# A change to a kernel

A Trainium2 kernel in raw Bass. Each change is traced through the code before it is run; then its result is given, and at the end why.

## The inputs

From the reference program:

~~~python
kernel_name = 'mk_flamingo_gated_d1_seqx_r4_635fb9'
~~~

The reference program's inputs, by name, type and shape:

~~~text
x: float32 [32, 128, 512]
ctx_512: float32 [32, 128, 128]
g_xattn: float32 [1]
g_ffn: float32 [1]
L0_xattn_Wq: float32 [2048, 512]
L0_xattn_w_kc_q: float32 [16, 128, 384]
L0_xattn_w_kc_kv: float32 [16, 128, 128]
L0_xattn_W_qr: float32 [16, 384, 64]
L0_xattn_W_kr: float32 [16, 128, 64]
L0_xattn_Wo: float32 [512, 2048]
L0_ffn_router: float32 [512, 8]
L0_ffn_w_up_gate: float32 [8, 512, 704]
L0_ffn_w_down: float32 [8, 352, 512]
L0_ffn_shared_w_up_gate: float32 [512, 2816]
L0_ffn_shared_w_down: float32 [1408, 512]
~~~

## The kernel

This version passes the check below. Parts that the changes do not touch are left out, as marked.

~~~python
from contextlib import ExitStack
import concourse.bass as bass
from concourse import mybir
F32 = mybir.dt.float32
BF16 = mybir.dt.bfloat16
I32 = mybir.dt.int32
F16 = mybir.dt.float16
ALU = mybir.AluOpType
ACT = mybir.ActivationFunctionType
AX = mybir.AxisListType
P = 128
NB = 32
S = 128
D = 512
KT = D // P
H = 16
R = 64
DQ = 384
NPAIR = H // 2
UPB = 4
NU = NB * UPB
NG = NB // 2
# ... lines 23 to 25 left out
E = 8
I = 352
CAP = 1280
J = 1408
JT = J // P
# ... lines 31 to 33 left out
IW = [P, P, I - 2 * P]
XW = KT * 2 * I + IT * D
XPIECE = XW // 4
TPX = CAP // P
NS = E * TPX
IP = IT * P
TOKEN_MID = NB * S // 2
HI, LO = 0, 1
PASSES = ((HI, HI), (HI, LO), (LO, HI))
# ... lines 43 to 49 stand in the diff
        def sem(name):
            return ctx.enter_context(nc.semaphore(name))
        def bank(name):
# ... lines 53 to 56 left out
        def words(n):
            at = taken[0]
            taken[0] += (n + 7) // 8 * 8
            assert taken[0] <= ARENA, taken[0]
# ... lines 61 to 67 stand in the diff
        gate_sb = words(2)
        tanh_sb = words(2)
        route_sb = words(2 * P + E + P)
# ... lines 71 to 73 left out
        logits = words(NB * E).rearrange("p (b e) -> p b e", e=E)
# ... lines 75 to 85 left out
        k_region = words(2 * NPAIR * 512)
# ... lines 87 to 111 left out
        pT = [halves(k_region[:, 5120 + i * 512:5632 + i * 512]).rearrange("p (l n) -> p l n", l=2) for i in range(4)]
# ... lines 113 to 115 left out
        x_ln = words(2 * D).rearrange("p (b n) -> p b n", b=2)
        xn1_rows = [halves(words(D)).rearrange("p (l n) -> p l n", l=2) for _ in range(2)]
        x1_region = words(2 * D)
        x1 = [r[:, i * D:(i + 1) * D] for r in (x1_region, k_region[:, 7168:8192]) for i in range(2)]
# ... lines 120 to 126 stand in the diff
        shifted = words(4)
        rstd = words(4)
        newton = words(4)
        work_region = arena[:, work_at:taken[0]]
        stage = words(2 * H * (D // 2 + 32))
# ... lines 132 to 150 left out
        def reuse(n, r=1):
            at = used[r]
# ... lines 153 to 161 left out
        either = reuse(8 * D)
# ... lines 163 to 184 left out
        o_bank = [bank("o0"), bank("o1")]
        p_bank = bank("p_bank")
        m_bank = bank("m_bank")
# ... lines 188 to 199 left out
        const_in, table_in = sem("const_in"), sem("table_in")
# ... lines 201 to 213 left out
        xn2_out = [sem("xn2_out0"), sem("xn2_out1")]
        scored, maxed, exped, inverted, normed = (sem("scored"), sem("maxed"), sem("exped"), sem("inverted"),
                                                  sem("normed"))
        share_hi, share_lo, pT_in = sem("share_hi"), sem("share_lo"), [sem(f"pT_in{i}") for i in range(4)]
        ct_mm, ct_hi, ct_lo = sem("ct_mm"), sem("ct_hi"), sem("ct_lo")
# ... lines 219 to 225 stand in the diff
        stat1, stat2 = sem("stat1"), sem("stat2")
        rsqrt_step, xn1_ready, xn2_ready = sem("rsqrt_step"), sem("xn1_ready"), sem("xn2_ready")
# ... lines 228 to 243 left out
        turn_begun, pad_zero = sem("turn_begun"), sem("pad_zero")
# ... lines 245 to 250 left out
        def wait(eng, s, c, per, it):
            if it is None:
                if c > 0:
                    eng.wait_ge(s, c)
            else:
                assert c > 0
                eng.wait_ge(s, it * per + c)
        def at(c, per, it):
            return c if it is None else it * per + c
        def run_steps(eng, step, last=LAST_STEP):
            for k in range(-12, LOOP_STEP):
                step(k, None)
            with eng.Fori(0, LOOPS) as it:
                for k in range(LOOP_STEP, LOOP_STEP + BODY):
                    step(k, it)
            for k in range(LOOP_STEP + BODY * LOOPS, last + 1):
                step(k, None)
        def within(i, n):
            return 0 <= i < n
# ... lines 270 to 279 left out
        def run_experts(eng, step, first=0, last=NS + 3):
# ... lines 281 to 295 left out
        def _(sp):
            def step(k, it):
                m = k % 8
                u = k + 3
                if within(u, NU):
                    wait(sp, share_lo, u + 1, 16, it)
                    if it is not None:
                        sp.sem_inc(turn_begun, 1)
                    sp.dma_start_transpose(pT[u % 4].rearrange("p l (h n) -> p (l h) n", h=4),
                                           share[u % 2].rearrange("p l n -> p (l n)")).then_inc(pT_in[u % 4], 16)
                if m == 1:
                    g = (k + 23) // 8
                    if within(g, NG):
                        wait(sp, ropeT_step, 5 * g, 10, it)
                        sp.dma_start(kvT_raw, kv_t[at(g, 2, it)]).then_inc(kvt_in, 16)
                if m == 5:
                    g = (k + 11) // 8
                    if within(g, NG):
                        wait(sp, ropeN_step, 6 * g, 12, it)
                        sp.dma_start(kvN_raw, kv_n[at(g, 2, it)]).then_inc(kvn_in, 16)
                if k % 4 == 0 and within(k // 4 - 1, NB):
                    b = k // 4 - 1
                    wait(sp, x1_done, b + 1, 4, it)
                    sp.dma_start(x1_d[at(b, 4, it)], x1[b % 4]).then_inc(x1_out[b % 2], 16)
                if m == 3:
                    g = k // 8 + 2
                    if within(g, NG):
                        for s in range(2):
                            wait(sp, xn1_lo, 2 * g + s + 1, 4, it)
                            if it is not None:
                                sp.sem_inc(turn_begun, 1)
# ... lines 327 to 329 left out
                if m == 4:
                    g = k // 8 + 3
# ... lines 332 to 361 stand in the diff
            def load_xs(g, it, parts=range(4)):
                for i in parts:
                    sp.dma_start_transpose(xs[g % 2].rearrange("p l t n -> p (l t) n")[:, :, i * S:(i + 1) * S],
                                           xn2_g[at(g, 2, it), i * S:(i + 1) * S]).then_inc(xs_in[g % 2], 16)
            wo_h = Wo_t.rearrange("(h k) n -> h k n", h=H)
            def load_m(h):
                wait(sp, mf_lo, h - 3, 0, None)
                sp.dma_start(mf_ring[:, h % 4, 0:D], wo_h[h]).then_inc(wo_in[h % 4], 16)
                sp.dma_start(mf_ring[:, h % 4, D:], w_kv[h]).then_inc(wo_in[h % 4], 16)
            def load_wsh(n):
                sp.wait_ge(m_mm, H)
                wait(sp, wsh_lo, n - 2, 0, None)
                sp.dma_start(wsh_raw[:, n % 3, :], w_shared[n // 2, :, (n % 2) * PIECE:(n % 2 + 1) * PIECE])\
                    .then_inc(wsh_in[n % 3], 16)
            def load_wx(n, it):
                wait(sp, wx_lo, n - 1, 8, it)
                sp.dma_start(wx_raw[:, n % 2, :], w_x[at(n // 4, 2, it), n % 4]).then_inc(wx_in[n % 2], 16)
            w_x = w_expert.rearrange("e p (r n) -> e r p n", r=4)
            w_qk4 = w_qk.rearrange("(t p) (c n) -> c p t n", t=3, c=4)
            W_qr4 = W_qr.rearrange("(t p) (c n) -> c p t n", t=3, c=4)
# ... lines 382 to 385 left out
            load_a(0)
# ... lines 387 to 393 stand in the diff
            Wq_h = Wq.rearrange("(h k) d -> k h d", h=H)
# ... lines 395 to 397 left out
            sp.dma_start(kr_stage, W_kr).then_inc(kr_in, 16)
            sp.dma_start(route_sb, route_const).then_inc(const_in, 16)
            sp.dma_start(token_sb, token_ids).then_inc(const_in, 16)
            sp.dma_start(gate_sb, gates).then_inc(const_in, 16)
            sp.dma_start(router_sb, router.rearrange("(t p) e -> p t e", t=KT)).then_inc(const_in, 16)
            for h in range(4):
                load_m(h)
            for k in range(-21, -12):
                step(k, None)
            for h in range(4, 8):
                load_m(h)
            run_steps(sp, step, NU - 2)
            sp.wait_ge(scored, NU // 2)
            for p in range(2):
                sp.wait_ge(xn2_out[p], 16 * 2)
# ... lines 413 to 424 stand in the diff
            for t in range(4):
# ... lines 426 to 431 left out
            xrow_v = xrow_d.rearrange("(e c p) d -> e c p d", e=E, p=P)
            def expert_step(k, it):
# ... lines 434 to 437 left out
                if within(i, NS):
                    wait(sp, xg_in[i % 4], 16 * (i // 4 + 1), 80, it)
                    if it is not None:
                        sp.sem_inc(turn_begun, 1)
# ... lines 442 to 444 left out
                if within(i, NS):
                    wait(sp, xo_up, i + 1, 20, it)
                    sp.dma_start(xrow_v[at(i // TPX, 2, it), i % TPX], xo[:, i % 4, :]).then_inc(xo_out[i % 4], 16)
                i = k - 1
                if within(i, NS):
                    wait(sp, xhl, i + 1, 20, it)
                    if it is not None:
                        sp.sem_inc(turn_begun, 1)
# ... lines 453 to 499 left out
        def _(pe):
            def step(k, it):
                m = k % 8
                u = k
                if within(u, NU):
# ... lines 505 to 511 left out
                    for h in range(4):
                        for a, w in PASSES:
                            mm = pe.matmul(o_bank[b % 2][:, :], lhsT=cT[u % 2][:, a, h, :], rhs=M_w[:, w, head_of(hg, h), :],
# ... lines 515 to 519 left out
                if within(u, NU):
# ... lines 521 to 525 left out
                    for n, (a, w) in enumerate(PASSES):
                        mm = pe.matmul(ctx_bank[u % 2][:, :], lhsT=kvN[g % 2][:, a, b % 2, :], rhs=pT[u % 4][:, w, :],
# ... lines 528 to 530 left out
                if within(u, NU) and u % 2 == 0:
# ... lines 532 to 535 left out
                    for i in range(4):
                        mp = 2 * hg + i
                        for n, (a, w) in enumerate(PASSES):
                            for s in range(2):
                                rows = slice(s * R, (s + 1) * R)
                                mm = pe.matmul(score_bank[s][:, i * S:(i + 1) * S], lhsT=qT[g % 2][rows, a, mp, cols],
                                               rhs=kT[g % 2][rows, w, mp, cols], start=(n == 0), stop=(n == 2))
                    mm.then_inc(scored, 1)
                q = k + 12
                if within(q, 8 * NG):
# ... lines 546 to 555 left out
                    for half in range(2):
# ... lines 557 to 559 left out
                        if j % 2 == 0:
                            for n in range(3 * KT):
                                t, (a, w) = n // 3, PASSES[n % 3]
                                mm = pe.matmul(o, lhsT=B_w[:, a, t, cols], rhs=xT1[g % 2][:, w, t, :],
                                               start=(n == 0), stop=(n == 3 * KT - 1))
                        else:
                            for n, (a, w) in enumerate(PASSES):
                                mm = pe.matmul(o, lhsT=Kr_w[:, a, cols], rhs=kvT[g % 2][:, w, :],
                                               start=(n == 0), stop=(n == 2))
                    mm.then_inc(pr_mm, 1)
                if -12 <= k < -4:
                    fuse_m(2 * (k + 12))
# ... lines 572 to 591 stand in the diff
                    pe.wait_ge(b_lo, 5 + h)
                else:
                    pe.wait_ge(m_lo, h - 1)
                for n, (a, w) in enumerate(PASSES):
                    mm = pe.matmul(o_bank[h % 2][:, :], lhsT=mf_w[:, h % 4, a, D:], rhs=mf_w[:, h % 4, w, 0:D],
                                   start=(n == 0), stop=(n == 2))
                mm.then_inc(m_mm, 1)
            for half in range(2):
                for h in range(8):
                    if h % 4 == 0:
                        pe.wait_ge(wa_in[2 * half + h // 4], 32)
                    for t in range(3):
# ... lines 604 to 610 stand in the diff
                half, t = n // KT, n % KT
                if n in (0, 3):
# ... lines 613 to 618 left out
                for h in range(8):
                    for i, (a, w) in enumerate(PASSES):
                        mm = pe.matmul(ab_bank[(n + 2) % 4][:, h * R:(h + 1) * R],
                                       lhsT=Wq_w[half][:, a, h, t * P:(t + 1) * P], rhs=A_w[:, w, 8 * half + h, :],
                                       start=(i == 0), stop=(i == 2))
                mm.then_inc(b_mm, 1)
            pe.wait_ge(const_in, 64)
            def gate_up(v, it, parts=(0, 1)):
                g, m = v // JT, v % JT
                wait(pe, h_mul, v - 1, 22, it)
                if m == 0:
                    wait(pe, xs_in[g % 2], 64 * (g // 2 + 1), 64, it)
                if g == 0:
                    pe.wait_ge(wsh_lo, 2 * (m + 1))
                for c in parts:
                    dst = (gate_bank, up_bank)[c][v % 2]
                    for n in range(3 * KT):
                        t, (a, w) = n // 3, PASSES[n % 3]
                        col = t * 2 * P + c * P
                        mm = pe.matmul(dst[:, :], lhsT=wsh[m][:, a, col:col + P], rhs=xs[g % 2][:, w, t, :],
                                       start=(n == 0), stop=(n == 3 * KT - 1))
                if 1 in parts:
                    mm.then_inc(gu_mm, 1)
            def down(v, it):
                g, m = v // JT, v % JT
                wait(pe, h_lo, v + 1, 22, it)
                for t in range(4):
                    if m == 0 and v > 0:
                        wait(pe, y_done, 4 * g - 3 + t, 8, it)
                    for n, (a, w) in enumerate(PASSES):
                        mm = pe.matmul(acc_bank[t][:, :], lhsT=hsh[v % 2][:, a, t * P:(t + 1) * P],
                                       rhs=wsh[m][:, w, KT * 2 * P:], start=(m == 0 and n == 0),
                                       stop=(m == JT - 1 and n == 2))
                    if v == 8 * JT - 1:
                        mm.then_inc(acc_mm, 1)
                if m == JT - 1 and v < 8 * JT - 1:
                    mm.then_inc(acc_mm, 1)
# ... lines 656 to 671 stand in the diff
                    pe.wait_ge(h_mul, 3)
                    pe.matmul(gate_bank[0][:, 0:N8], lhsT=route_sb[:, 0:P], rhs=mask32, start=True, stop=True)
# ... lines 674 to 677 left out
                if v == 14:
                    pe.wait_ge(h_mul, 13)
                    pe.wait_ge(onehots, 8)
                    for n in range(2 * NB):
                        mm = pe.matmul(gate_bank[0][:, 0:NS], lhsT=low_is[:, n // NB, n % NB, :],
                                       rhs=high_is[:, n // NB, n % NB, :], start=(n == 0), stop=(n == 2 * NB - 1))
# ... lines 684 to 692 stand in the diff
            down(21, None)
            pe.wait_ge(h_mul, 22)
# ... lines 695 to 700 left out
            def expert_gate_up(i, it):
# ... lines 702 to 706 left out
                for c, (banks, done) in enumerate(((gate_bank, xgate_mm), (up_bank, xup_mm))):
                    for n in range(3 * KT):
                        t, (a, w) = n // 3, PASSES[n % 3]
                        col = t * 2 * I + c * I
                        mm = pe.matmul(banks[i % 2][:, 0:I], lhsT=xgT[i % 4][:, a, t, :],
                                       rhs=wx[e % 2][:, w, col:col + I], start=(n == 0), stop=(n == 3 * KT - 1))
                    mm.then_inc(done, 1)
            def expert_down(i, it):
# ... lines 715 to 717 left out
                for j in range(IT):
                    for n, (a, w) in enumerate(PASSES):
                        col = KT * 2 * I + j * D
                        mm = pe.matmul(xd_bank[i % 2][:, :], lhsT=hxT[i % 4][0:IW[j], a, j, :],
                                       rhs=wx[e % 2][0:IW[j], w, col:col + D], start=(j == 0 and n == 0),
                                       stop=(j == IT - 1 and n == 2))
                mm.then_inc(xd_mm, 1)
# ... lines 725 to 738 left out
        def _(act):
            def step(k, it):
                m = k % 8
                u = k + 4
                if within(u, NU):
                    wait(act, normed, u + 1, 16, it)
                    wait(act, pT_in[(u - 2) % 4], 16 * ((u - 2) // 4 + 1), 64, it)
# ... lines 746 to 751 stand in the diff
                    for s in range(2):
                        wait(act, xn1_ready, 2 * g + s + 1, 4, it)
                        act.copy(xn1_rows[s][:, HI, :], x_ln[:, s, :]).then_inc(xn1_hi, 1)
                if k % 2 == 1:
                    exps(k + 6, it)
                u = k + 2
                if within(u, NU):
                    wait(act, ct_mm, u + 1, 16, it)
                    act.copy(cT[u % 2][:, HI].rearrange("p h n -> p (h n)"), ctx_bank[u % 2][:, :]).then_inc(ct_hi, 1)
                if k % 2 == 0:
                    exps(k + 6, it)
                upper_piece(k + 12, it)
                if -12 <= k < -4:
                    for h in (2 * (k + 12), 2 * (k + 12) + 1):
                        act.wait_ge(m_mm, h + 1)
                        act.copy(M_w[:, HI, h, :], o_bank[h % 2][:, :]).then_inc(m_hi, 1)
# ... lines 768 to 785 stand in the diff
                if within(u, NU):
                    wait(act, maxed, u + 1, 16, it)
                    for h in range(4):
                        mm = act.activation(prob[:, u % 4, h, :], score_bank[u % 2][:, h * S:(h + 1) * S], ACT.Exp,
                                            bias=neg_max[:, u % 4, h:h + 1], accum_out=den[:, u % 4, h:h + 1])
                    mm.then_inc(exped, 1)
            def upper_mf(h):
                act.wait_ge(wo_in[h % 4], 32 * (h // 4 + 1))
                wait(act, m_mm, h - 3, 0, None)
                act.copy(mf_w[:, h % 4, HI, :], mf_ring[:, h % 4, :]).then_inc(mf_hi, 1)
# ... lines 796 to 809 left out
            def split_wx(n, it):
# ... lines 811 to 814 left out
                act.copy(wx[e % 2][:, HI, r * XPIECE:(r + 1) * XPIECE], wx_raw[:, n % 2, :]).then_inc(wx_hi, 1)
# ... lines 816 to 819 left out
            def upper_wq(h):
                if h % 4 == 0:
                    act.wait_ge(wq_in[h // 4], 16)
                act.copy(Wq_w[h // 8][:, HI, h % 8, :], Wq_sb[:, h, :]).then_inc(wq_hi, 1)
# ... lines 824 to 840 left out
            act.copy(Kr_w[:, HI, :], kr_stage).then_inc(kr_hi, 1)
            act.wait_ge(const_in, 64)
            act.activation(tanh_sb, gate_sb, ACT.Tanh).then_inc(tanh_done, 1)
            for n in range(4, 8):
                upper_b(n)
# ... lines 846 to 855 stand in the diff
                if v == 4:
                    act.wait_ge(ranked, 1)
                    act.copy(rt_rank, gate_bank[0][:, 0:N8])
                    act.copy(rt_count, gate_bank[0][:, N8:2 * N8]).then_inc(rank_up, 1)
# ... lines 860 to 871 left out
            def expert_step(k, it):
# ... lines 873 to 879 left out
                if within(i, NS):
                    wait(act, xd_mm, i + 1, 20, it)
                    wait(act, xo_out[i % 4], 16 * (i // 4), 80, it)
                    act.copy(xo[:, i % 4, :], xd_bank[i % 2][:, :]).then_inc(xo_up, 1)
# ... lines 884 to 892 left out
        def _(dve):
            def lower(dst, src, hi):
                return dve.tensor_tensor(dst, src, hi, ALU.subtract)
            def step(k, it):
                m = k % 8
                c = k // 8
                g2, g1 = c - 1, c + 2
# ... lines 900 to 916 left out
                if within(u, NU):
                    wait(dve, share_hi, u + 1, 16, it)
                    lower(share[u % 2][:, LO, :], prob[:, u % 4].rearrange("p h n -> p (h n)"),
                          share[u % 2][:, HI, :]).then_inc(share_lo, 1)
                if k % 4 == 3 and within(k // 4, NB):
# ... lines 922 to 926 left out
                    dve.scalar_tensor_tensor(out=x1[b % 4], in0=o_bank[b % 2][:, :], scalar=tanh_sb[:, 0:1],
                                             in1=x1[b % 4], op0=ALU.mult, op1=ALU.add).then_inc(x1_done, 1)
                u = k + 2
                if within(u, NU):
                    wait(dve, ct_hi, u + 1, 16, it)
                    lower(cT[u % 2][:, LO].rearrange("p h n -> p (h n)"), ctx_bank[u % 2][:, :],
                          cT[u % 2][:, HI].rearrange("p h n -> p (h n)")).then_inc(ct_lo, 1)
# ... lines 934 to 936 left out
                if m == 2 and within(c + 2, NG):
# ... lines 938 to 943 stand in the diff
                    g, j = q // 8, q % 8
                    jp = slice(2 * (j // 2), 2 * (j // 2) + 2)
                    dst = (qT, kT)[j % 2][g % 2]
                    lower(dst[:, LO, jp, :], piece_bank(q)[:, :].rearrange("p (m n) -> p m n", m=2),
                          dst[:, HI, jp, :]).then_inc(pr_lo, 1)
# ... lines 949 to 969 stand in the diff
                    dve.bn_stats(stats[:, b % 2, :], x1[b % 4]).then_inc(stat2, 1)
                if m == 6 and within(c + 3, NG):
                    g = c + 3
# ... lines 973 to 978 stand in the diff
                    dve.tensor_reduce(neg_max[:, u % 4, :], score_bank[u % 2][:, :].rearrange("p (h n) -> p h n", h=4),
                                      AX.X, ALU.max, negate=True).then_inc(maxed, 1)
            def rsqrt_link(i, g2, g1, it):
                has2, has1 = within(g2, NG), within(g1, NG)
# ... lines 983 to 989 left out
                wait(dve, rsqrt_step, RSQRT_OPS * g1 + i - 1, 2 * RSQRT_OPS, it)
# ... lines 991 to 1019 left out
            def norm_2(s, g2, g1, it):
                if within(g2, NG):
                    b = 2 * g2 + s
                    wait(dve, rsqrt_step, RSQRT_OPS * (g1 + 1), 2 * RSQRT_OPS, it)
                    wait(dve, xn2_lo, b - 1, 4, it)
                    dve.tensor_scalar(xn2[:, s, :], x1[b % 4], mean_var[:, s, 0:1], rstd[:, s:s + 1],
                                      ALU.subtract, ALU.mult).then_inc(xn2_ready, 1)
# ... lines 1027 to 1034 left out
            def lower_b(n):
                dve.wait_ge(b_hi, n + 1)
                cols = slice((n // KT) * 512, (n // KT + 1) * 512)
                lower(B_w[:, LO, n % KT, cols], ab_bank[(n + 2) % 4][:, :], B_w[:, HI, n % KT, cols]).then_inc(b_lo, 1)
# ... lines 1039 to 1050 left out
            lower(Kr_w[:, LO, :], kr_stage, Kr_w[:, HI, :]).then_inc(kr_lo, 1)
# ... lines 1052 to 1054 left out
            for i in range(3):
                ins = dve.tensor_copy(router_w[:, :, i, :], router_sb)
                ins.then_inc(router_split, 1)
                if i < 2:
                    dve.wait_ge(router_split, 2 * i + 1)
# ... lines 1060 to 1066 stand in the diff
                wait(dve, h_mul, v + 1, 22, it)
                dve.tensor_copy(hsh[v % 2][:, HI, :], h32[v % 2]).then_inc(h_hi, 1)
                wait(dve, h_hi, v + 1, 22, it)
                lower(hsh[v % 2][:, LO, :], h32[v % 2], hsh[v % 2][:, HI, :]).then_inc(h_lo, 1)
            def add_shared(g, it):
                if g < 7:
                    wait(dve, acc_mm, g + 1, 2, it)
                wait(dve, y_in, 16 * (g + 1 if it is None and g < 2 else g + 3), 32, it)
                for t in range(4):
# ... lines 1076 to 1078 left out
                    dve.scalar_tensor_tensor(out=y_sb[:, t, :], in0=acc_bank[t][:, :], scalar=tanh_sb[:, 1:2],
                                             in1=y_sb[:, t, :], op0=ALU.mult, op1=ALU.add).then_inc(y_done, 1)
            def add_experts(t, it):
# ... lines 1082 to 1087 left out
                for c, done in enumerate((comb_1, comb_2)):
                    dve.scalar_tensor_tensor(out=y_sb[:, i, :], in0=r_sb[:, 2 * i + c, :],
                                             scalar=weight_now[:, 2 * i + c:2 * i + c + 1], in1=y_sb[:, i, :],
                                             op0=ALU.mult, op1=ALU.add).then_inc(done, 1)
# ... lines 1092 to 1155 left out
            def high_hot(r):
                c, rows = r // 2, slice(r % 2 * 16, r % 2 * 16 + 16)
                link(dve.tensor_tensor(high_is[:, c, rows, :],
                                       ramp_up[:, 0:NS].unsqueeze(1).broadcast_to([P, 16, NS]),
                                       slot_high[:, c, rows].unsqueeze(2).broadcast_to([P, 16, NS]), ALU.is_equal))
                dve.tensor_tensor(high_is[:, c, rows, :], high_is[:, c, rows, :],
                                  token_sb[:, rows].unsqueeze(2).broadcast_to([P, 16, NS]),
# ... lines 1163 to 1174 stand in the diff
                lower(wsh[n // 2][:, LO, cols], wsh_raw[:, n % 3, :], wsh[n // 2][:, HI, cols]).then_inc(wsh_lo, 1)
            attention_over(dve)
# ... lines 1177 to 1179 left out
            for v in range(2, 22):
# ... lines 1181 to 1196 left out
                if v == 13:
                    dve.wait_ge(slots_mm, 1)
                    dve.tensor_scalar(slot_tokens, gate_bank[0][:, 0:NS], float(TOKEN_MID), None,
                                      ALU.add).then_inc(slots_up, 1)
# ... lines 1201 to 1230 left out
        def _(pool):
# ... lines 1232 to 1234 left out
            def step(k, it):
# ... lines 1236 to 1241 left out
                if within(u, NU):
                    wait(pool, inverted, u + 1, 16, it)
# ... lines 1244 to 1257 stand in the diff
                                           ALU.subtract).then_inc(xn2_rest, 1)
                if m == 0 and within(c + 2, NG):
# ... lines 1260 to 1269 left out
                    link(pool.tensor_tensor(a, raw[:, 0], both(0), ALU.mult), 1)
                    link(pool.tensor_tensor(b, raw[:, 1], both(1), ALU.mult), 2)
# ... lines 1272 to 1279 stand in the diff
                        ins.then_inc(ropeN_step, 1)
                        wait(pool, ropeN_step, base + i, 12, it)
                    wait(pool, kvn_in, 16 * (g + 1), 32, it)
                    wait(pool, ct_mm, 8 * (g - 1), 16, it)
# ... lines 1284 to 1294 left out
            def lower_mf(h):
                pool.wait_ge(mf_hi, h + 1)
                pool.tensor_tensor(mf_w[:, h % 4, LO, :], mf_ring[:, h % 4, :], mf_w[:, h % 4, HI, :],
                                   ALU.subtract).then_inc(mf_lo, 1)
            def lower_wsh(n):
                pool.wait_ge(wsh_hi, n + 1)
                cols = slice((n % 2) * PIECE, (n % 2 + 1) * PIECE)
                pool.tensor_tensor(wsh[n // 2][:, LO, cols], wsh_raw[:, n % 3, :], wsh[n // 2][:, HI, cols],
# ... lines 1303 to 1309 stand in the diff
                pool.wait_ge(wq_hi, h + 1)
                pool.tensor_tensor(Wq_w[h // 8][:, LO, h % 8, :], Wq_sb[:, h, :], Wq_w[h // 8][:, HI, h % 8, :],
# ... lines 1312 to 1315 left out
            run_steps(pool, step)
            def wait_first(s, c, per, it, i):
                wait(pool, s, c, per, it)
                if it is not None:
                    pool.tensor_tensor(waited[:, i:i + 1], one, one, ALU.add)
# ... lines 1321 to 1328 left out
            def gather(i, it):
                e = i // TPX
                wait_first(xgT_in[i % 4], 16 * (i // 4), 80, it, i % (2 * TPX))
                if i % TPX == 0:
                    cols = at(TPX * e, 2 * TPX, it)
                    pool.tensor_copy(ids[:, e % 2, :], slot_tokens[:, cols:cols + TPX] if it is None else
                                     slot_tokens[:, bass.ds(cols, TPX)]).then_inc(ids_now, 1)
# ... lines 1336 to 1374 left out
def kernel(**inputs):
# ... lines 1376 to 1381 left out
    kv_t = ctxt.transpose(0, 3, 1, 2)
    kv_t = np.stack([kv_t, np.concatenate([kv_t[:, P // 2:], kv_t[:, :P // 2]], axis=1)], axis=2)
# ... lines 1384 to 1389 left out
    w_shared = np.concatenate([gu, f["L0_ffn_shared_w_down"].reshape(JT, P, D)], axis=2)
# ... lines 1391 to 1393 left out
    w_expert = np.concatenate([gu, dn], axis=2)
    arrays = {
        "x": f["x"],
        "kv_t": np.ascontiguousarray(kv_t.reshape(NG, P, 2, 2 * S)),
        "kv_n": np.ascontiguousarray(ctxt.transpose(0, 2, 1, 3)),
        "gates": np.ascontiguousarray(np.broadcast_to(np.concatenate([f["g_xattn"], f["g_ffn"]]), (P, 2))),
        "Wq": f["L0_xattn_Wq"],
        "w_qk": np.ascontiguousarray(f["L0_xattn_w_kc_q"].transpose(2, 0, 1).reshape(DQ, H * P)),
        "W_qr": np.ascontiguousarray(f["L0_xattn_W_qr"].transpose(1, 0, 2).reshape(DQ, H * R)),
        "W_kr": np.ascontiguousarray(f["L0_xattn_W_kr"].transpose(1, 0, 2).reshape(P, H * R)),
        "w_kv": f["L0_xattn_w_kc_kv"],
# ... lines 1405 to 1411 stand in the diff
                                       np.broadcast_to(E - np.arange(E), (P, E)),
                                       np.broadcast_to(np.arange(P), (P, P))], axis=1).astype(np.float32),
        "token_ids": (np.arange(NB)[None, :] * P + np.arange(P)[:, None] - TOKEN_MID).astype(np.float32),
    }
    args = [nc.dram_tensor(k, a.shape, mybir.dt.from_np(a.dtype), kind="ExternalInput").ap()
            for k, a in arrays.items()]
    out = nc.dram_tensor("result", (NB, S, D), F32, kind="ExternalOutput").ap()
# ... lines 1419 to 1421 left out
~~~

## The check

Each version is built for the chip and then run in the instruction-level simulator with its race detector on. The run must end, and the outputs must be finite and agree with the reference within bounds. A version can fail by a data race, a semaphore race, a deadlock, NaN or inf, wrong values, a read of memory that it has not written, or a refusal by the build. The simulator fills memory that was never written with NaN and refuses most reads of bytes that still belong to an earlier tile.

## Change 1, to the kernel above

~~~diff
--- before.py
+++ after.py
@@ -43,7 +43,7 @@
 FIRST_STEP, LOOP_STEP, LOOPS, LAST_STEP = -24, 16, 5, 135
 FFN_FIRST = 98
 BODY = 16
-def build(nc, x, kv_t, kv_n, gates, Wq, w_qk, W_qr, W_kr, w_kv, Wo_t, router, tables, ident, w_shared, w_expert,
+def build(nc, x, kv_t, kv_n, gates, Wq, w_qk, W_qr, W_kr, w_kv, Wo_t, router, tables, w_shared, w_expert,
           route_const, token_ids, out):
     ctx = ExitStack()
     with ctx:
@@ -61,7 +61,6 @@
             return arena[:, at:at + n]
         def halves(region):
             return region.bitcast(BF16)
-        ident_sb = words(P)
         table_sb = words(4 * P)
         router_sb = words(KT * E).rearrange("p (t e) -> p t e", t=KT)
         router_w = halves(words(KT * 3 * E // 2)).rearrange("p (t w e) -> p t w e", t=KT, w=3)
@@ -120,7 +119,10 @@
         factor_at = taken[0]
         xn2 = words(2 * D).rearrange("p (b n) -> p b n", b=2)
         xn2_rows = [halves(words(3 * D // 2)).rearrange("p (l n) -> p l n", l=3) for _ in range(2)]
-        xT2 = halves(words(768)).rearrange("p (l t n) -> p l t n", l=3, t=KT)
+        xT2_region = words(3 * D // 2)
+        def xT2(b):
+            region = xT2_region if b < NB - 1 else k_region[:, 5120:5888]
+            return halves(region).rearrange("p (l t n) -> p l t n", l=3, t=KT)
         stats = words(4 * 6).rearrange("p (c n) -> p c n", c=4)
         mean_var = words(8).rearrange("p (c n) -> p c n", c=4)
         var_eps = words(4)
@@ -219,7 +221,7 @@
         o_mm, x1_done = sem("o_mm"), sem("x1_done")
         pr_mm, pr_hi, pr_lo = sem("pr_mm"), sem("pr_hi"), sem("pr_lo")
         xn2_rest, xn2_mid, xn2_lo = sem("xn2_rest"), sem("xn2_mid"), sem("xn2_lo")
-        xT2_in, router_split = sem("xT2_in"), sem("router_split")
+        xT2_in, router_split = [sem("xT2_in0"), sem("xT2_in1")], sem("router_split")
         xn1_hi, xn1_lo = sem("xn1_hi"), sem("xn1_lo")
         xT1_in = [sem("xT1_in0"), sem("xT1_in1")]
         lg_mm, lg_up, xn2_hi = sem("lg_mm"), sem("lg_up"), sem("xn2_hi")
@@ -332,30 +334,36 @@
                     if within(g, NG) and g > 0:
                         wait(sp, xn1_lo, 2 * g, 4, it)
                         sp.dma_start(x_ln, x_g[at(g, 2, it)]).then_inc(xln_in, 16)
-                if m == 4:
+                if m == 5:
                     g = k // 8 - 1
                     for b in (2 * g + 4, 2 * g + 5):
                         if within(b, NB):
                             wait(sp, x1_out[b % 2], 16 * (b // 2 - 1), 32, it)
                             wait(sp, xn2_ready, b - 3, 4, it)
                             sp.dma_start(x1[b % 4], x[at(b, 4, it)]).then_inc(xres_in[b % 2], 16)
-                if m in (4, 6):
-                    b = 2 * (k // 8 - 1) + (m - 4) // 2
+                if m in (6, 7):
+                    b = 2 * (k // 8 - 1) + m - 6
                     if within(b, NB):
                         wait(sp, xn2_lo, b + 1, 4, it)
                         sp.dma_start(xn2_b[at(b, 4, it)],
                                      xn2_rows[b % 2][:, 0:2, :].rearrange("p l n -> p (l n)"))\
                             .then_inc(xn2_out[b % 2], 16)
-                        wait(sp, lg_mm, b, 4, it)
-                        if it is not None:
-                            sp.sem_inc(turn_begun, 1)
-                        sp.dma_start_transpose(xT2.rearrange("p l t n -> p (l t) n"),
-                                               xn2_rows[b % 2].rearrange("p l n -> p (l n)")).then_inc(xT2_in, 16)
+                if m == 6:
+                    turn_xn2(2 * (k // 8 - 1), it)
+                if m == 0 and k // 8 - 2 < NG - 1:
+                    turn_xn2(2 * (k // 8 - 2) + 1, it)
                 if -12 <= k < -8:
                     load_m(2 * (k + 12) + 8)
                     load_m(2 * (k + 12) + 9)
                 if it is None and (k - FFN_FIRST) % 2 == 1 and within((k - FFN_FIRST + 1) // 2, 12):
                     load_wsh((k - FFN_FIRST + 1) // 2)
+            def turn_xn2(b, it):
+                if within(b, NB):
+                    wait(sp, lg_mm, b if b < NB - 1 else 0, 4, it)
+                    if it is not None:
+                        sp.sem_inc(turn_begun, 1)
+                    sp.dma_start_transpose(xT2(b).rearrange("p l t n -> p (l t) n"),
+                                           xn2_rows[b % 2].rearrange("p l n -> p (l n)")).then_inc(xT2_in[b % 2], 16)
             x_g = x.rearrange("(g b) s d -> g s b d", b=2)
             xn2_b = xn2_d.rearrange("(b s) n -> b s n", b=NB)
             xn2_g = xn2_d.rearrange("(g r) n -> g r n", g=8)
@@ -387,7 +395,6 @@
             sp.dma_start(x_ln, x_g[0]).then_inc(xln_in, 16)
             load_a(1)
             step(-23, None)
-            sp.dma_start(ident_sb, ident).then_inc(table_in, 16)
             sp.dma_start(table_sb, tables).then_inc(table_in, 16)
             load_a(2)
             load_a(3)
@@ -413,12 +420,16 @@
             load_xs(0, None)
             for k in range(NU - 1, LAST_STEP + 1):
                 step(k, None)
+            sp.wait_ge(ct_mm, NU)
+            turn_xn2(NB - 1, None)
+            load_wsh(12)
+            load_wsh(13)
             x1_t = x1_d.rearrange("(g b) s d -> g s b d", b=4)
             y_t = y_d.rearrange("(g b) s d -> g s b d", b=4)
             attention_over(sp)
             load_xs(1, None)
             sp.dma_start(y_sb, x1_t[0]).then_inc(y_in, 16)
-            for n in range(12, 2 * JT):
+            for n in range(14, 2 * JT):
                 load_wsh(n)
             sp.wait_ge(gu_mm, 11)
             load_xs(2, None)
@@ -572,20 +583,21 @@
                     fuse_m(2 * (k + 12) + 1)
                 misc(k, it)
             def misc(k, it):
-                m = k % 8
                 c = k // 8
-                if m in (5, 7):
-                    b = 2 * (c - 1) + (m - 5) // 2
-                    if within(b, NB):
-                        wait(pe, xT2_in, 16 * (b + 1), 64, it)
+                if k % 8 in (7, 1):
+                    b = 2 * (c - 1) if k % 8 == 7 else 2 * c - 3
+                    if within(b, NB - 2):
                         wait(pe, lg_up, b, 4, it)
-                        if b == 0:
-                            pe.wait_ge(router_split, 5)
-                        for n in range(3 * KT):
-                            mm = pe.matmul(m_bank[:, 0:3 * E], lhsT=xT2[:, n // KT, n % KT, :],
-                                           rhs=router_w[:, n % KT].rearrange("p w e -> p (w e)"),
-                                           start=(n == 0), stop=(n == 3 * KT - 1))
-                        mm.then_inc(lg_mm, 1)
+                        route(b, m_bank, it)
+            def route(b, bank, it):
+                wait(pe, xT2_in[b % 2], 16 * (b // 2 + 1), 32, it)
+                if b == 0:
+                    pe.wait_ge(router_split, 5)
+                for n in range(3 * KT):
+                    mm = pe.matmul(bank[:, 0:3 * E], lhsT=xT2(b)[:, n // KT, n % KT, :],
+                                   rhs=router_w[:, n % KT].rearrange("p w e -> p (w e)"),
+                                   start=(n == 0), stop=(n == 3 * KT - 1))
+                mm.then_inc(lg_mm, 1)
             def fuse_m(h):
                 pe.wait_ge(mf_lo, h + 1)
                 if h < 2:
@@ -604,7 +616,7 @@
                         mm = pe.matmul(ab_bank[half][:, h * R:(h + 1) * R], lhsT=wqk_sb[:, t, 8 * half + h, :],
                                        rhs=wqr_sb[:, t, 8 * half + h, :], start=(t == 0), stop=(t == 2))
                 mm.then_inc(a_mm, 1)
-            pe.wait_ge(table_in, 32)
+            pe.wait_ge(table_in, 16)
             for k in range(FIRST_STEP, -12):
                 step(k, None)
             for n in range(8):
@@ -656,16 +668,16 @@
             for k in range(-12, NU):
                 step(k, None)
             gate_up(0, None)
-            for k in range(NU, LAST_STEP - 2):
+            for k in range(NU, LAST_STEP + 1):
                 step(k, None)
-            gate_up(1, None, (0,))
-            step(LAST_STEP - 2, None)
+            pe.wait_ge(lg_up, NB - 2)
+            gate_up(1, None)
+            gate_up(2, None, (0,))
             pe.wait_ge(x1_done, NB)
+            for b in (NB - 2, NB - 1):
+                route(b, o_bank[b % 2], None)
+            pe.wait_ge(lg_up, NB)
             down(0, None)
-            for k in range(LAST_STEP - 1, LAST_STEP + 1):
-                step(k, None)
-            pe.wait_ge(x1_done, NB)
-            pe.wait_ge(lg_up, NB)
             for v in range(22):
                 if v == 4:
                     pe.wait_ge(masked, 1)
@@ -684,9 +696,9 @@
                     mm.then_inc(slots_mm, 1)
                     down(13, None)
                     pe.wait_ge(slots_up, 1)
-                if v == 1:
-                    gate_up(1, None, (1,))
-                if v > 1:
+                if v == 2:
+                    gate_up(2, None, (1,))
+                if v > 2:
                     gate_up(v, None)
                 if v not in (0, 1, 4, 14):
                     down(v - 1, None)
@@ -746,6 +758,18 @@
                     act.copy(share[u % 2][:, HI, :], prob[:, u % 4].rearrange("p h n -> p (h n)"))\
                         .then_inc(share_hi, 1)
                 c = k // 8
+                if m in (5, 6):
+                    b = 2 * (c - 1) + m - 5
+                    if within(b, NB):
+                        wait(act, xn2_rest, b + 1, 4, it)
+                        act.copy(xn2_rows[b % 2][:, 1, :], xn2[:, b % 2, :]).then_inc(xn2_mid, 1)
+                if m in (4, 5):
+                    b = 2 * (c - 1) + m - 4
+                    if within(b, NB):
+                        wait(act, xn2_ready, b + 1, 4, it)
+                        wait(act, xn2_out[b % 2], 16 * (b // 2), 32, it)
+                        wait(act, xT2_in[b % 2], 16 * (b // 2), 32, it)
+                        act.copy(xn2_rows[b % 2][:, HI, :], xn2[:, b % 2, :]).then_inc(xn2_hi, 1)
                 if m == 2 and within(c + 2, NG):
                     g = c + 2
                     wait(act, xT1_in[(g - 1) % 2], 32 * ((g - 1) // 2 + 1), 32, it)
@@ -768,18 +792,6 @@
                     for h in (2 * (k + 12) + 4, 2 * (k + 12) + 5):
                         if h < H:
                             upper_mf(h)
-                if m in (3, 4):
-                    b = 2 * (c - 1) + m - 3
-                    if within(b, NB):
-                        wait(act, xn2_rest, b + 1, 4, it)
-                        act.copy(xn2_rows[b % 2][:, 1, :], xn2[:, b % 2, :]).then_inc(xn2_mid, 1)
-                if m in (2, 3):
-                    b = 2 * (c - 1) + m - 2
-                    if within(b, NB):
-                        wait(act, xn2_ready, b + 1, 4, it)
-                        wait(act, xn2_out[b % 2], 16 * (b // 2), 32, it)
-                        wait(act, xT2_in, 16 * (b - 1), 64, it)
-                        act.copy(xn2_rows[b % 2][:, HI, :], xn2[:, b % 2, :]).then_inc(xn2_hi, 1)
                 if it is None and (k - FFN_FIRST) % 2 == 0 and within((k - FFN_FIRST) // 2, 12):
                     split_wsh((k - FFN_FIRST) // 2)
             def exps(u, it):
@@ -846,10 +858,8 @@
             def silu_step(v, it):
                 wait(act, gu_mm, v + 1, 22, it)
                 act.activation(silu[v % 2], gate_bank[v % 2][:, :], ACT.Silu).then_inc(silu_done, 1)
-            run_steps(act, step, NU + 3)
+            run_steps(act, step)
             silu_step(0, None)
-            for k in range(NU + 4, LAST_STEP + 1):
-                step(k, None)
             silu_step(1, None)
             attention_over(act)
             for v in range(1, 22):
@@ -938,6 +948,8 @@
                     for s in range(2):
                         wait(dve, xn1_hi, 2 * (c + 2) + s + 1, 4, it)
                         lower(xn1_rows[s][:, LO, :], x_ln[:, s, :], xn1_rows[s][:, HI, :]).then_inc(xn1_lo, 1)
+                if m == 4:
+                    norm_2(1, g2, g1, it)
                 q = k + 12
                 if within(q, 8 * NG):
                     wait(dve, pr_hi, q + 1, 16, it)
@@ -949,21 +961,16 @@
                 links(*((4, 5) if m == 0 else (7, 8, 9, 10, 11)))
                 if m == 1:
                     norm_1(g1, it)
+                if m == 3:
                     norm_2(0, g2, g1, it)
-                if m == 2:
-                    norm_2(1, g2, g1, it)
                 if -12 <= k < -4:
                     for h in (2 * (k + 12), 2 * (k + 12) + 1):
                         dve.wait_ge(m_hi, h + 1)
                         lower(M_w[:, LO, h, :], o_bank[h % 2][:, :], M_w[:, HI, h, :]).then_inc(m_lo, 1)
-                if m in (6, 0):
-                    b = 2 * (c - 1) if m == 6 else 2 * c - 3
-                    if within(b, NB):
-                        wait(dve, lg_mm, b + 1, 4, it)
-                        parts = m_bank[:, 0:3 * E].rearrange("p (w e) -> p e w", w=3)
-                        dve.tensor_reduce(logits[:, b, :] if it is None else logits[:, bass.ds(at(b, 4, it), 1), :],
-                                          parts if it is None else parts.unsqueeze(1), AX.X, ALU.add)\
-                            .then_inc(lg_up, 1)
+                if m in (0, 2):
+                    b = 2 * c - 4 if m == 0 else 2 * c - 3
+                    if within(b, NB - 2):
+                        logits_of(b, m_bank, it)
                 if k % 4 == 3 and within(k // 4, NB):
                     b = k // 4
                     wait(dve, x1_done, b + 1, 4, it)
@@ -973,6 +980,11 @@
                     wait(dve, xln_in, 16 * (g + 1), 32, it)
                     for s in range(2):
                         dve.bn_stats(stats[:, 2 + s, :], x_ln[:, s, :]).then_inc(stat1, 1)
+            def logits_of(b, bank, it):
+                wait(dve, lg_mm, b + 1, 4, it)
+                parts = bank[:, 0:3 * E].rearrange("p (w e) -> p e w", w=3)
+                dve.tensor_reduce(logits[:, b, :] if it is None else logits[:, bass.ds(at(b, 4, it), 1), :],
+                                  parts if it is None else parts.unsqueeze(1), AX.X, ALU.add).then_inc(lg_up, 1)
             def row_max(u, it):
                 if within(u, NU):
                     wait(dve, scored, u // 2 + 1, 8, it)
@@ -1060,7 +1072,7 @@
                     dve.tensor_tensor(router_sb, router_sb, router_w[:, :, i, :], ALU.subtract)\
                         .then_inc(router_split, 1)
                     dve.wait_ge(router_split, 2 * i + 2)
-            run_steps(dve, step, LAST_STEP - 2)
+            run_steps(dve, step)
             def hidden(v, it):
                 wait(dve, silu_done, v + 1, 22, it)
                 dve.tensor_tensor(h32[v % 2], silu[v % 2], up_bank[v % 2][:, :], ALU.mult).then_inc(h_mul, 1)
@@ -1163,12 +1175,9 @@
                                   ALU.mult).then_inc(onehots, 1)
             ramp_up = route_sb[:, 2 * P + E:]
             hidden(0, None)
-            for k in range(LAST_STEP - 1, LAST_STEP + 1):
-                step(k, None)
-            dve.wait_ge(lg_mm, NB)
-            dve.tensor_reduce(logits[:, NB - 1, :], m_bank[:, 0:3 * E].rearrange("p (w e) -> p e w", w=3), AX.X,
-                              ALU.add).then_inc(lg_up, 1)
             hidden(1, None)
+            for b in (NB - 2, NB - 1):
+                logits_of(b, o_bank[b % 2], None)
             def lower_wsh(n):
                 dve.wait_ge(wsh_hi, n + 1)
                 cols = slice((n % 2) * PIECE, (n % 2 + 1) * PIECE)
@@ -1244,14 +1253,14 @@
                     pool.tensor_tensor(prob[:, u % 4], prob[:, u % 4],
                                        rden[:, u % 4, :].unsqueeze(2).broadcast_to([P, 4, S]),
                                        ALU.mult).then_inc(normed, 1)
-                if m in (3, 4):
-                    b = 2 * (c - 1) + m - 3
+                if m in (5, 6):
+                    b = 2 * (c - 1) + m - 5
                     if within(b, NB):
                         wait(pool, xn2_mid, b + 1, 4, it)
                         pool.tensor_tensor(xn2_rows[b % 2][:, 2, :], xn2[:, b % 2, :], xn2_rows[b % 2][:, 1, :],
                                            ALU.subtract).then_inc(xn2_lo, 1)
-                if m in (2, 3):
-                    b = 2 * (c - 1) + m - 2
+                if m in (4, 5):
+                    b = 2 * (c - 1) + m - 4
                     if within(b, NB):
                         wait(pool, xn2_hi, b + 1, 4, it)
                         pool.tensor_tensor(xn2[:, b % 2, :], xn2[:, b % 2, :], xn2_rows[b % 2][:, HI, :],
@@ -1272,8 +1281,8 @@
                     link(pool.tensor_tensor(kvT[g % 2][:, HI, :], rope_a, rope_b, ALU.add), 3)
                     link(pool.tensor_tensor(a, a, b, ALU.add), 4)
                     link(pool.tensor_tensor(kvT[g % 2][:, LO, :], rope_a, kvT[g % 2][:, HI, :], ALU.subtract), 5)
-                if m == 4 and within((k + 4) // 8, NG):
-                    g = (k + 4) // 8
+                if m == 1 and within((k + 7) // 8, NG):
+                    g = (k + 7) // 8
                     a, b = (r.rearrange("p (b n) -> p b n", b=2) for r in (rope_a, rope_b))
                     base = 6 * g
                     def link(ins, i):
@@ -1303,7 +1312,7 @@
                                    ALU.subtract).then_inc(wsh_lo, 1)
             pool.memset(one, 1.0).then_inc(zeroed, 1)
             pool.wait_ge(zeroed, 1)
-            pool.wait_ge(table_in, 32)
+            pool.wait_ge(table_in, 16)
             for k in range(FIRST_STEP, -12):
                 step(k, None)
             for h in range(1, H, 2):
@@ -1405,7 +1414,6 @@
         "Wo_t": np.ascontiguousarray(f["L0_xattn_Wo"].T),
         "router": f["L0_ffn_router"],
         "tables": np.concatenate([cos.T, sin.T, cos, sin], axis=1).astype(np.float32),
-        "ident": np.eye(P, dtype=np.float32),
         "w_shared": w_shared,
         "w_expert": w_expert,
         "route_const": np.concatenate([np.triu(np.ones((P, P)), 1), np.ones((P, P)),
~~~

### Trace

1. Hunks in order.
- `ident`, `ident_sb`, its DMA and host array go; `table_in` waits on PE and Pool drop from 32 to 16.
- `xT2` becomes `xT2(b)`: `xT2_region`, or `k_region[:, 5120:5888]` for b=31.
- `xT2_in` splits by parity.
- SP: x1 loads move to m=5, `xn2_b` stores to m=6,7; `turn_xn2` runs at m=6 (even b), m=0 (odd b up to 29), and after `ct_mm >= NU` for b=31; `load_wsh(12)`, `(13)` move before `attention_over(sp)`.
- PE: `route` at m=7,1 for b<30; tail becomes `gate_up(1)`, `gate_up(2,(0,))`, routes 30/31 into `o_bank`, `lg_up >= NB`, `down(0)`.
- ACT: xn2 hi/mid copies move to m=4,5 and 5,6; `silu_step(0)` follows all steps.
- DVE: `norm_2` at m=3,4; `logits_of` at m=0,2; logits 30/31 after `hidden(1)`.
- Pool: rest at m=4,5, lo at m=5,6; ropeN at m=1.

2. `table_in`. One DMA remains (`table_sb`), so 16 means fully landed. No printed line reads `ident_sb`.

3. xn2 chain, group c (b0=2(c-1), b1=b0+1). DVE norm b0 at m3, b1 at m4. ACT hi b0 at m4; at m5 mid b0 then hi b1; mid b1 at m6. Pool rest b0 at m4; at m5 lo b0 then rest b1; lo b1 at m6. SP stores at m6, m7. Each wait names an earlier or same-step producer, and counts rise in b order. In the loop (k=16..31) b runs 2..5 for the stores, per 4, matching `wait(sp, xn2_lo, b + 1, 4, it)`.

4. `xT2_in` counts. Parity p gets 16 per b, so after b it holds 16*(b//2+1). Two per parity per trip gives 32, as written. PE in loop trip 0: k=17 b=1, k=23 b=2, k=25 b=3, k=31 b=4; `lg_up` waits have c=b>0. SP: k=16 b=1, k=22 b=2, k=24 b=3, k=30 b=4. ACT: k=20 b=2 waits `xT2_in[0] >= 16`, c>0. All asserts hold. Could two transposes share a semaphore in flight? Transpose b+2 waits `lg_mm >= b+2`, after route b consumed it. Transpose 31 has no such wait, but it follows transpose 30 on SP, which waited `lg_mm >= 30`, route 29 done. Closed.

5. Is the transpose source ready? Even b: the store just before waits `xn2_lo >= b+1`. Odd b: SP waited `xn2_lo >= b+1` at m7 of the previous step. b=31: waited 32 at k=135. The overwrite of `xn2_rows[b % 2]` by hi b waits both `xn2_out` and `xT2_in[b % 2] >= 16*(b//2)`, the transpose of b-2. Mid and lo follow hi through `xn2_hi`, `xn2_rest`, `xn2_mid`.

6. `xT2_region` and `m_bank`. Transpose b waits `lg_mm >= b` (route b-1 finished reading). Route b waits `lg_up >= b` before writing `m_bank`. Timing: transpose b0 at SP 8c+6, route at PE 8c+7, logits at DVE 8c+8 (2c'-4=b0); transpose b1 at SP 8c+8, route PE 8c+9, logits DVE 8c+10. Last in steps: transpose 29 at k=128 (14<15), route 29 at 129, logits 29 at 130, transpose 30 at 134.

7. Does SP stall PE? SP at step k issues `pT` for u=k+3 before its turn; PE's context matmul u is consumed by ACT at k=u-2, so PE needs u=k+2 at step k. PE reaching 8c+7 needs `pT` 8c+9, issued at SP 8c+6 ahead of the turn. PE 8c+9 needs `pT` 8c+11, issued at SP 8c+8 ahead of `lg_mm >= b1`, which PE step 8c+7 gives. No cycle.

8. x1 reload at m=5: b=2g+4, 2g+5 with g=c-1 wait `xn2_ready >= b-3`, at most 2c, given by DVE step 8c+4. The consumer for b=2c+2 is DVE at k=8c+11. The slot's earlier readers, bn_stats and `norm_2`, are finished by that wait, and the `x1_out` wait is unchanged.

9. xT2(31) alias. Words 5120..5888 cover `pT[0]` and half of `pT[1]`; `x1` starts at 7168. `ct_mm >= NU` means all 128 context matmuls, the readers of `pT`, are complete, and each had waited for its `pT` DMA. Who reuses these bytes later, and whether `xs` or `wsh` alias them, is in left-out lines.

10. ropeN at k=8g-7. It waits `kvn_in >= 16*(g+1)`, loaded by SP at k=8g-11 after `ropeN_step >= 6g` from Pool 8g-15. It waits `ct_mm >= 8*(g-1)`: u=8g-9 runs at PE step 8g-11, earlier. In the loop g=3 (k=17) and 4 (k=25), per 12, and g=2 ran at k=9 before the loop. Order with ropeT (m=0) on the shared `rope_a`: T of g+1 at 8g-8, N of g at 8g-7, T again at 8g. The neighbours alternate as before; the waits between them are left out.

11. Tail, deadlock question. PE `gate_up(0)` waits `wsh_lo >= 2`, `xs_in[0]`; ACT `silu_step(0)` comes after step 135, and no wait of the steps is on PE beyond step 135. DVE: `hidden(0)`, `hidden(1)` need silu 0, 1, from `gate_up(0)`, `gate_up(1)`. `gate_up(2,(0,))` waits `h_mul >= 1` (bank 0 free) and `wsh_lo >= 6`. Routes 30/31 then wait transposes from SP, which depend on `lg_mm >= 30` and `ct_mm`, both earlier. DVE logits follow, `lg_up` reaches 32. `load_wsh(12)` waits `wsh_lo >= 10`, `(13)` waits 11; splits 0..11 lie inside the steps (k=98..120), and both loads come after `turn_xn2(31)`.

12. Tail banks. Routes write `o_bank[0]`, `[1]` after `x1_done >= NB`, when DVE's reads are complete, each with `start=(n == 0)`, 24 columns. `down(0)` comes after `lg_up >= NB`, which covers any `acc_bank` alias of `o_bank` or `m_bank`. `gate_up(1)` follows `lg_up >= 30` and PE's own steps; `gate_bank[1]` was written at this point before, `up_bank[1]` moved earlier, ahead of `x1_done >= NB`. If it aliased `o_bank` it would clash with the routes; its definition is left out, and the new `lg_up >= NB - 2` fits an `m_bank` alias. `gu_mm` counts: 0, 1, then v=2 part 1 in the loop, in order. `up_bank[0]` at v=2 is covered by `h_mul >= 1`. Where `down(1)`, skipped... v=2 calls `down(1)`, waiting `h_lo >= 2`, given by `hidden(1)`.

13. `wsh_raw` slots 0,1 for n=12,13: previous tenants 9 and 10 are released by `wsh_lo >= n-2`. Whether `wsh_raw` lies in attention memory is not shown; loads 0..11 use the same slots during attention.

14. Weighing. No printed line gives a race, count mismatch or cycle. The riskiest new access is the transpose of b=31 onto `pT[0..1]`, closed by `sp.wait_ge(ct_mm, NU)`; next is the early `up_bank[1]` write, whose alias is unseen. The forecast is a pass.

Verdict before the run: it passes the check (chance of passing: 66 in 100).

### Result

The version passed the check.

## Why change 1 passed

A near version failed with a semaphore race:

~~~text
SemaphoreRace: PE (I-8518) waits for semaphore $163 xT2_in >= 496, which can be met by SP (I-674) (incremented it to 496) and also by SP (I-678) (incremented it to 512): on hardware the wait may pass after either.
~~~

From that version to this one:

~~~diff
--- before.py
+++ after.py
@@ -222,5 +222,5 @@
         pr_mm, pr_hi, pr_lo = sem("pr_mm"), sem("pr_hi"), sem("pr_lo")
         xn2_rest, xn2_mid, xn2_lo = sem("xn2_rest"), sem("xn2_mid"), sem("xn2_lo")
-        xT2_in, router_split = sem("xT2_in"), sem("router_split")
+        xT2_in, router_split = [sem("xT2_in0"), sem("xT2_in1")], sem("router_split")
         xn1_hi, xn1_lo = sem("xn1_hi"), sem("xn1_lo")
         xT1_in = [sem("xT1_in0"), sem("xT1_in1")]
@@ -364,5 +364,5 @@
                         sp.sem_inc(turn_begun, 1)
                     sp.dma_start_transpose(xT2(b).rearrange("p l t n -> p (l t) n"),
-                                           xn2_rows[b % 2].rearrange("p l n -> p (l n)")).then_inc(xT2_in, 16)
+                                           xn2_rows[b % 2].rearrange("p l n -> p (l n)")).then_inc(xT2_in[b % 2], 16)
             x_g = x.rearrange("(g b) s d -> g s b d", b=2)
             xn2_b = xn2_d.rearrange("(b s) n -> b s n", b=NB)
@@ -591,5 +591,5 @@
                         route(b, m_bank, it)
             def route(b, bank, it):
-                wait(pe, xT2_in, 16 * (b + 1), 64, it)
+                wait(pe, xT2_in[b % 2], 16 * (b // 2 + 1), 32, it)
                 if b == 0:
                     pe.wait_ge(router_split, 5)
@@ -769,5 +769,5 @@
                         wait(act, xn2_ready, b + 1, 4, it)
                         wait(act, xn2_out[b % 2], 16 * (b // 2), 32, it)
-                        wait(act, xT2_in, 16 * (b - 1), 64, it)
+                        wait(act, xT2_in[b % 2], 16 * (b // 2), 32, it)
                         act.copy(xn2_rows[b % 2][:, HI, :], xn2[:, b % 2, :]).then_inc(xn2_hi, 1)
                 if m == 2 and within(c + 2, NG):
~~~

The weakest place is the last pair of transposes. For b=31, `wait(sp, lg_mm, b if b < NB - 1 else 0, 4, it)` waits for nothing, so transpose 31 can be issued before route 30 runs and be in flight together with transpose 30.

In the near version both increment a single `xT2_in`. Route 30 waits for `16 * (b + 1)` = 496. The message names two SP increments, to 496 and to 512: I-674 and I-678. Each transpose adds 16 in order of b, so by the count these are transposes 30 and 31.

The deciding rule is in the message and in the Trainium skill, "DMA: Bandwidth & Descriptors". When two DMAs in flight share a semaphore, the later one's early completions can fill the earlier one's count, so where a wait counts only the earlier one, each in-flight slot needs its own semaphore. The message and the page agree. Before the change, every transpose waited for `lg_mm >= b`, which kept one in flight at a time.

Here `.then_inc(xT2_in[b % 2], 16)` separates the pair. Route 30 waits for `xT2_in[0] >= 256` and route 31 for `xT2_in[1] >= 256`, and each is the final count of its semaphore. Transpose 31's predecessor on parity 1 is transpose 29. SP had already passed `lg_mm >= 30` for transpose 30, so route 29 had seen 240 on that semaphore. A chip run: not run.

The trace in hindsight. Step 4 decided it: it asked whether two transposes share a semaphore in flight and closed b=31 through transpose 30's `lg_mm >= 30`. It did not state that 30 and 31 overlap and are separated only by the parity split, and step 14 ranked the `pT` alias above this.

Steps 7 and 10 inferred PE's context offset u=k+2 from ACT's `ct_mm` wait, since PE's own line is left out. Step 10 also took the ropeT index and the `rope_a` waits unseen. Steps 9, 12 and 13 left the aliases of `k_region[:, 5120:5888]`, `up_bank[1]` and `wsh_raw` open. The pass shows no race there in the simulator only.

To carry over. When a change gives one trip of a DMA stream its own buffer and drops the wait that kept it behind its predecessor's consumer, list which DMAs can now be in flight together. Check that they increment different semaphores wherever a wait counts only some of them, and recount each wait per semaphore.
